# A change to a kernel

A Trainium2 kernel in raw Bass for eight cores. Each change is traced through the code before it is run; then its result is given, and at the end why.

## The kernel

This version passes the check below. Parts that the changes do not touch are left out, as marked.

~~~python
import math
from contextlib import ExitStack
import concourse.bass as bass
from concourse import mybir
F32 = mybir.dt.float32
F32R = mybir.dt.float32r
F16 = mybir.dt.float16
I32 = mybir.dt.int32
ALU = mybir.AluOpType
ACT = mybir.ActivationFunctionType
AX = mybir.AxisListType
CORES = 8
P = 128
CHUNK = 512
# ... lines 15 to 17 left out
CONTEXT = 361
GUESS_SCALE = -0.5 * math.log(2.0) / 2 ** 23
GUESS_BIAS = 0.5 * math.log(2.0) * (127 - 0.043)
def xattn_moe_program(nc, head, ck_in, w_qv, w_moe, out):
    N, D = out.shape
    _, KT, CW = ck_in.shape
    M = CONTEXT
    E = (head.shape[1] - D - P) // KT
    UNITS = w_moe.shape[0]
    CHUNKS = UNITS // 3
    FE = CHUNKS * CHUNK // E
    FT = CHUNK // P
    H = 32
    HD = D // H
    HV = HD + 1
    MT = [(r, min(P, M - r)) for r in range(0, M, P)]
# ... lines 34 to 60 stand in the diff
    order.append((CHUNKS - 1, 2))
    unit_at = {unit: u for u, unit in enumerate(order)}
    with ExitStack() as ctx:
        def sem(name):
            return ctx.enter_context(nc.semaphore(name))
        def tensors(stack):
            return (lambda name, shape, dt=F32: stack.enter_context(nc.sbuf_tensor(name, shape, dt)),
                    lambda name, shape, dt=F32: stack.enter_context(nc.psum_tensor(name, shape, dt)))
        sb, _ = tensors(ctx)
        head_sb = sb("head_sb", [P, D + P + KT * E])
        x_in_sb, id32 = head_sb[0:N, 0:D], head_sb[:, D:D + P]
        gate_w = head_sb[:, D + P:].rearrange("p (k e) -> p k e", k=KT)
        id16 = sb("id16", [P, P], F16)
        x1 = sb("x1", [N, D])
# ... lines 75 to 104 stand in the diff
        q_stack = sb("q_stack", [N, H, 4, HD], F16)
        k_stack = [sb(f"k_stack{i}", [P, H, 4, HD], F16) for i in range(2)]
        kn = [sb(f"kn{i}", [P, D]) for i in range(3)]
        xt = sb("xt", [P, KT, N])
        stats_x, mv_x, rstd_xb = sb("stats_x", [N, 6]), sb("mv_x", [N, 2]), sb("rstd_xb", [N, 2])
        sq = [sb(f"sq{i}", [P, H, HV]) for i in range(2)]
        ms, guess, rinv = [sb(name, [P, len(ITEMS), H]) for name in ("ms", "guess", "rinv")]
        nt = [sb(f"nt{i}", [P, len(ITEMS), H]) for i in range(3)]
        proj_bytes = nc.sbuf_base - proj_base
        proj.close()
        sb, _ = tensors(ctx)
        parts += [[sb(f"w_hi{i}", [P, KT, CHUNK], F32R), sb(f"w_lo{i}", [P, KT, CHUNK], F32R)] for i in (4, 5)]
        att = ExitStack()
# ... lines 118 to 135 stand in the diff
        a_parts = [[sb(f"a_hi{i}", [P, FT, N], F32R), sb(f"a_lo{i}", [P, FT, N], F32R)] for i in range(2)]
        silu_g = [sb(f"silu_g{i}", [N, CHUNK]) for i in range(2)]
        act = [sb(f"act{i}", [N, CHUNK]) for i in range(2)]
        tail = ExitStack()
        _, ps = tensors(tail)
        ps("later_g_bank", [P, 2, 512])
        ht_bank = ps("ht_bank", [P, 2, 512])
        tail.close()
        _, ps = tensors(ctx)
        g_bank = ps("g_bank", [P, 2, 512])
        u_bank = ps("u_bank", [P, 2, 512])
        y_bank = ps("y_bank", [P, 512])
        lg_bank = ps("lg_bank", [P, 512])
        at_bank = ps("at_bank", [P, 2, 512])
        head_in = sem("head_in")
        ck_landed, wq_in, wv_in = [sem(f"ck_landed{k}") for k in range(KT)], [sem(f"wq_in{i}") for i in range(2)], [sem(f"wv_in{i}") for i in range(2)]
        raw_in = [sem(f"raw_in{i}") for i in range(RAW_ALL)]
        consts, id16_made, table_loaded = sem("consts"), sem("id16_made"), sem("table_loaded")
# ... lines 154 to 167 stand in the diff
        lg_done, lg_made, negm_made, pexp_made = sem("lg_done"), sem("lg_made"), sem("negm_made"), sem("pexp_made")
        gate_step, rest_made, cw_made = sem("gate_step"), sem("rest_made"), sem("cw_made")
        hi_made, hi_made_dve, lo_made = sem("hi_made"), sem("hi_made_dve"), sem("lo_made")
        g_done, u_done, d_done = sem("g_done"), sem("u_done"), sem("d_done")
        silu_made, act_made = sem("silu_made"), sem("act_made")
        at_done, a_hi_made, a_lo_made = sem("at_done"), sem("a_hi_made"), sem("a_lo_made")
        y_done, y_made, out_written = sem("y_done"), sem("y_made"), sem("out_written")
        block = ctx.enter_context(nc.Block())
        def wait(eng, semaphore, value):
            if value > 0:
                eng.wait_ge(semaphore, value)
        def carry_wait():
            nc.vector.memset(carrier[:, :], 0.0)
        def raw_index(u):
            if u < FIRST_LATER:
                return u % RAW
            n = (u - FIRST_LATER) % RAW_ALL
            return RAW + n if n < RAW_LATER else (FIRST_LATER + n - RAW_LATER) % RAW
        def raw_before(u):
            return max((n for n in range(u) if raw_index(n) == raw_index(u)), default=None)
        def wait_raw(eng, u):
            eng.wait_ge(raw_in[raw_index(u)], 16 * sum(raw_index(n) == raw_index(u) for n in range(u + 1)))
        def part(u, which):
            return parts[SLOT_ORDER[u % SLOTS]][which]
        def slot_free(eng, u):
# ... lines 193 to 203 stand in the diff
            pairs = slice(8 * r, 8 * r + 8)
            if ITEMS[p][0] == "k":
                r0 = MT[ITEMS[p][1]][0]
# ... lines 207 to 222 stand in the diff
            return (lg_bank[0:N, 0:D // 2], g_bank[0:N, CHUNKS % 2, 0:D // 2])[i]
        def segments(j):
            cuts = sorted({0, CHUNK} | {e * FE - j * CHUNK for e in range(E) if 0 < e * FE - j * CHUNK < CHUNK})
            return [(a, b, (j * CHUNK + a) // FE) for a, b in zip(cuts, cuts[1:])]
        @block.sync
        def _(sp):
            sp.dma_start(head_sb[:, :], head).then_inc(head_in, 16)
            for i in range(2):
                ks = slice(i * KT // 2, (i + 1) * KT // 2)
                sp.dma_start(w_q[:, ks, :], w_qv[0][:, ks, :]).then_inc(wq_in[i], 16)
            for k in range(KT):
                sp.dma_start(ck[:, k, :], ck_in[:, k, :]).then_inc(ck_landed[k], 16)
            for i in range(2):
                ks = slice(i * KT // 2, (i + 1) * KT // 2)
                sp.dma_start(w_v[:, ks, :], w_qv[1][:, ks, :]).then_inc(wv_in[i], 16)
            for u, (j, which) in enumerate(order):
                i, before = raw_index(u), raw_before(u)
                if before is not None:
                    sp.wait_ge(lo_made, before + 1)
                elif i >= RAW:
                    sp.wait_ge(scores_done, STEPS)
                elif i == RAW_V:
                    sp.wait_ge(wv_lo_made, 2)
# ... lines 246 to 252 stand in the diff
                sp.wait_ge(y_made, i + 1)
                sp.dma_start(out[:, cols], x1[:, cols]).then_inc(out_written, 16)
            sp.wait_ge(out_written, 2 * 16)
        @block.gpsimd
        def _(pool):
            nc.gpsimd.memset(minus_half[:, :], -0.5).then_inc(consts, 1)
            nc.gpsimd.memset(guess_bias[:, :], GUESS_BIAS).then_inc(consts, 1)
            nc.gpsimd.memset(ms[:, :, :], 1.0).then_inc(consts, 1)
            for i in range(2):
                nc.gpsimd.memset(sq[i][:, :, HD:HV], RMS_EPS).then_inc(consts, 1)
            pool.wait_ge(consts, 2)
            def layer_scale(rstd_b, var_made, scale_made):
# ... lines 265 to 278 stand in the diff
            nc.scalar.activation(neg_m[:, :], guess_bias[0:N, :], ACT.Exp).then_inc(table_loaded, 1)
            sc.wait_ge(table_loaded, 1)
            def split_hi(u):
                wait_raw(sc, u)
                slot_free(sc, u)
                nc.scalar.activation(part(u, 0)[:, :, :], raw[raw_index(u)][:, :, :], ACT.Copy).then_inc(hi_made, 1)
            def squares(p):
                rows = ROWS[p]
                sc.wait_ge(kq_done, p + 1)
                wait(sc, sums_made, p - 1)
                if p == 0:
                    sc.wait_ge(consts, CONSTS_SQ)
                nc.scalar.activation(sq[p % 2][0:rows, :, 0:HD], projected(p).rearrange("p (h d) -> p h d", d=HD),
                                     ACT.Square, scale=float(HD) ** -0.5).then_inc(sq_made, 1)
            def rsqrt_guess(b):
                items = slice(BATCHES[b].start, BATCHES[b].stop)
# ... lines 295 to 309 stand in the diff
                    last = nc.scalar.activation(dst, src, ACT.Copy)
                last.then_inc(evacuated[r], 1)
            def copy_v(t):
                rows = MT[t][1]
                sc.wait_ge(v_done, t + 1)
# ... lines 315 to 365 stand in the diff
                ks = slice(i * KT // 2, (i + 1) * KT // 2)
                nc.scalar.activation(h_parts[0][:, ks, :].rearrange("p k t -> p (k t)"), ht_bank[:, i, 0:KT // 2 * N],
                                     ACT.Copy).then_inc(h_hi_made, 1)
            for i in range(2):
                ks = slice(i * KT // 2, (i + 1) * KT // 2)
                sc.wait_ge(h_lo_made, i + 1)
                nc.scalar.activation(ht[:, ks, :].rearrange("p k t -> p (k t)"), ht_bank[:, i, 0:KT // 2 * N], ACT.Copy).then_inc(ht_made, 1)
            split_hi(4)
            sc.wait_ge(negm_made, 1)
            nc.scalar.activation(pexp[:, :], lg[:, :], ACT.Exp, bias=neg_m[:, :], accum_out=pinv[:, 0:1]).then_inc(pexp_made, 1)
            def act_hi(j):
                sc.wait_ge(at_done, j + 1)
                if j >= 2:
                    sc.wait_ge(d_done, j - 1)
                nc.scalar.activation(a_parts[j % 2][0][:, :, :].rearrange("p k t -> p (k t)"), at_bank[:, j % 2, 0:FT * N],
                                     ACT.Copy).then_inc(a_hi_made, 1)
            sc.wait_ge(rstd_h, 1)
# ... lines 383 to 395 left out
        def _(dve):
# ... lines 397 to 404 left out
            def sums(p):
                rows = ROWS[p]
                dve.wait_ge(sq_made, p + 1)
                if p == 0:
                    dve.wait_ge(consts, CONSTS_SQ)
                nc.vector.tensor_reduce(ms[0:rows, p, :], sq[p % 2][0:rows, :, :], AX.X, ALU.add).then_inc(sums_made, 1)
            def newton_steps(b):
# ... lines 412 to 414 left out
                wait(dve, rinv_made, b)
                nc.vector.tensor_tensor(nt[0][:, items, :], v, y, ALU.mult).then_inc(newton, 1)
                dve.wait_ge(newton, done + 1)
                nc.vector.scalar_tensor_tensor(nt[1][:, items, :], nt[0][:, items, :], -0.5, y, ALU.mult, ALU.mult).then_inc(newton, 1)
                dve.wait_ge(newton, done + 2)
                nc.vector.scalar_tensor_tensor(nt[2][:, items, :], nt[1][:, items, :], 1.5, y, ALU.add, ALU.mult).then_inc(newton, 1)
                dve.wait_ge(newton, done + 3)
                y = nt[2][:, items, :]
                nc.vector.tensor_tensor(nt[0][:, items, :], v, y, ALU.mult).then_inc(newton, 1)
                dve.wait_ge(newton, done + 4)
                nc.vector.scalar_tensor_tensor(nt[1][:, items, :], nt[0][:, items, :], -0.5, y, ALU.mult, ALU.mult).then_inc(newton, 1)
                dve.wait_ge(newton, done + 5)
                nc.vector.scalar_tensor_tensor(rinv[:, items, :], nt[1][:, items, :], 1.5, y, ALU.add, ALU.mult).then_inc(rinv_made, 1)
            def normed(p):
                rows = ROWS[p]
                wait(dve, p_lo_made, p - 2)
                dve.wait_ge(rinv_made, [p in items for items in BATCHES].index(True) + 1)
# ... lines 432 to 449 stand in the diff
                    last = nc.vector.tensor_copy(dst, src)
                last.then_inc(evacuated[r], 1)
            def outputs(b):
# ... lines 453 to 460 stand in the diff
                                        o_inv[:, heads].unsqueeze(2).broadcast_to([N, len(groups) * GH, HD]), ALU.mult).then_inc(o_normed, 1)
                dve.wait_ge(o_normed, b + 1)
# ... lines 463 to 472 stand in the diff
                nc.vector.tensor_tensor(wv_parts[1][:, ks, :], w_v[:, ks, :], wv_parts[0][:, ks, :].bitcast(F32),
                                        ALU.subtract).then_inc(wv_lo_made, 1)
            nc.vector.memset(warm[:, :], 0.0).then_inc(warm_made, 1)
            nc.vector.memset(carrier[:, :], 0.0)
            dve.wait_ge(head_in, 16)
            nc.vector.bn_stats(stats_x[:, :], x_in_sb).then_inc(bn_x, 1)
            dve.wait_ge(bn_x, 1)
            carry_wait()
            nc.vector.bn_aggr(mv_x[:, :], stats_x[:, :]).then_inc(bn_x, 1)
            dve.wait_ge(bn_x, 2)
            nc.vector.tensor_scalar(rstd_xb[:, 0:1], mv_x[:, 1:2], LN_EPS, None, ALU.add).then_inc(var_x, 1)
            dve.wait_ge(rstd_x, 1)
# ... lines 485 to 525 stand in the diff
            nc.vector.tensor_scalar(rstd_hb[:, 0:1], mv_h[:, 1:2], LN_EPS, None, ALU.add).then_inc(var_h, 1)
            for i in range(2):
                dve.wait_ge(h_hi_made, i + 1)
                ks = slice(i * KT // 2, (i + 1) * KT // 2)
                nc.vector.tensor_tensor(h_parts[1][:, ks, :].rearrange("p k t -> p (k t)"), ht_bank[:, i, 0:KT // 2 * N],
                                        h_parts[0][:, ks, :].bitcast(F32).rearrange("p k t -> p (k t)"), ALU.subtract).then_inc(h_lo_made, 1)
            split_lo(3)
            dve.wait_ge(lg_done, 1)
            dve.wait_ge(rstd_h, 1)
            nc.vector.tensor_scalar(lg[:, :], lg_bank[0:N, 0:E], rstd_hb[:, 1:2], None, ALU.mult).then_inc(lg_made, 1)
# ... lines 536 to 539 left out
            nc.vector.tensor_scalar(neg_m[:, :], top_l[:, 0:1], -1.0, None, ALU.mult).then_inc(negm_made, 1)
# ... lines 541 to 543 left out
            dve.wait_ge(consts, CONSTS_TOP)
# ... lines 545 to 558 left out
            def act_lo(j):
                dve.wait_ge(a_hi_made, j + 1)
                a = a_parts[j % 2]
                nc.vector.tensor_tensor(a[1][:, :, :].rearrange("p k t -> p (k t)"), at_bank[:, j % 2, 0:FT * N],
                                        a[0][:, :, :].bitcast(F32).rearrange("p k t -> p (k t)"), ALU.subtract).then_inc(a_lo_made, 1)
            ahead = 4
            for j in range(CHUNKS):
                before = range(ahead, min(ahead + 1, UNITS))
                after = range(before.stop, min(before.stop + (2 if j > 0 else 1), UNITS))
# ... lines 568 to 574 left out
                wait(dve, at_done, j - 1)
                for a, b, e in segments(j):
                    last = nc.vector.scalar_tensor_tensor(act[j % 2][:, a:b], u_bank[0:N, j % 2, a:b], cw[:, e:e + 1],
                                                          silu_g[j % 2][:, a:b], ALU.mult, ALU.mult)
                last.then_inc(act_made, 1)
                for u in after:
                    split_lo(u)
# ... lines 582 to 588 stand in the diff
                nc.vector.tensor_tensor(x1[:, cols], x1[:, cols], last_y(i), ALU.add).then_inc(y_made, 1)
        @block.tensor
        def _(pe):
            def project_q():
                pe.wait_ge(xt_made, 1)
                for k in range(KT):
# ... lines 595 to 615 stand in the diff
            def stack_transposes(p):
                rows = ROWS[p]
                if ITEMS[p][0] == "q":
                    pe.wait_ge(p_lo_made, p + 1)
                else:
                    pe.wait_ge(k_doubled, ITEMS[p][1] + 1)
                for r in range(2):
                    wait(pe, evacuated[r], p)
                    for a in range(8):
                        h = 2 * (8 * r + a)
                        pair = stack(p)[0:rows, h:h + 2, :, :].rearrange("p h s d -> p (h s d)")
# ... lines 627 to 693 stand in the diff
                    k = i * KT // 2 + n
                    last = nc.tensor.transpose(ht_bank[:, i, n * N:(n + 1) * N], xhat[:, k * P:(k + 1) * P], id32[0:N, 0:N])
                last.then_inc(ht_done, 1)
            def gate_logits():
                pe.wait_ge(ht_made, 2)
                for k in range(KT):
                    last = nc.tensor.matmul(lg_bank[0:N, 0:E], ht[:, k, :], gate_w[:, k, :], start=(k == 0), stop=(k == KT - 1))
                last.then_inc(lg_done, 1)
            def hidden(j, which, bank, done):
                u = unit_at[(j, which)]
                pe.wait_ge(lo_made, u + 1)
                for i in range(2):
                    ks = range(i * KT // 2, (i + 1) * KT // 2)
                    if (j, which) == (0, 0):
                        pe.wait_ge(h_hi_made, i + 1)
                    for n, (a, b) in enumerate(CASES):
                        if (j, which) == (0, 0) and a == 1:
                            pe.wait_ge(h_lo_made, i + 1)
                        for k in ks:
                            last = nc.tensor.matmul(bank[0:N, j % 2, :], h_parts[a][:, k, :], part(u, b)[:, k, :],
# ... lines 714 to 717 left out
            def act_transposes(j):
                pe.wait_ge(act_made, j + 1)
                wait(pe, a_lo_made, j - 1)
                for f in range(FT):
                    last = nc.tensor.transpose(at_bank[:, j % 2, f * N:(f + 1) * N], act[j % 2][:, f * P:(f + 1) * P], id32[0:N, 0:N])
                last.then_inc(at_done, 1)
            def down(j, fs=range(FT)):
# ... lines 725 to 727 left out
                for f in fs:
                    for n, (a, b) in enumerate(CASES):
                        last = nc.tensor.matmul(y_bank[0:N, :], a_parts[j % 2][a][:, f, :], part(u, b)[:, f, :],
# ... lines 731 to 749 left out
            for i in range(2):
                for f in range(FT):
                    for n, (a, b) in enumerate(CASES):
                        last = nc.tensor.matmul(last_y(i), a_parts[(CHUNKS - 1) % 2][a][:, f, :],
# ... lines 754 to 756 left out
def kernel(x, ctx_2048, L0_xattn_Wq, L0_xattn_Wk, L0_xattn_Wv, L0_ffn_gate_w, L0_ffn_w_gate, L0_ffn_w_up, L0_ffn_w_down):
# ... lines 758 to 760 left out
    B, N, D = x.shape
    M = ctx_2048.shape[1]
    E, F, _ = L0_ffn_w_gate.shape
    KT, CHUNKS = D // P, E * F // CHUNK
# ... lines 765 to 769 left out
    keys = np.broadcast_to(k_major(kv[0::2]), (B, P, KT, D))
    ck = np.concatenate([keys, ctx_t, np.zeros((B, P, KT, -(D + M) % P), np.float32)], axis=3)
    tokens = np.concatenate([np.asarray(x), np.zeros((B, P - N, D), np.float32)], axis=1)
    consts = np.concatenate([np.eye(P, dtype=np.float32), k_major(L0_ffn_gate_w).reshape(P, KT * E)], axis=1)
# ... lines 774 to 788 left out
~~~

## The check

Each version is built for the chip and then run in the instruction-level simulator with its race detector on. The run must end, and the outputs must be finite and agree with the reference within bounds. A version can fail by a data race, a semaphore race, a deadlock, NaN or inf, wrong values, a read of memory that it has not written, or a refusal by the build. The simulator fills memory that was never written with NaN and refuses most reads of bytes that still belong to an earlier tile.

## Change 1, to the kernel above

~~~diff
--- before.py
+++ after.py
@@ -34,27 +34,29 @@
     MTS = len(MT)
     PAIRS = H // 2
     GH = 4
+    QUAD = 32
     HG = H // GH
-    STEP = [(g, t) for t in range(MTS) for g in range(4)]
-    STEP += [(g, t) for g in range(4, HG) for t in range(MTS)]
+    STEP = [((0, 1), 0), ((2, 3), 0), ((4, 5), 0), ((6, 7), 0), ((0, 1), 1), ((2, 3), 1)]
+    STEP += [((0, 1), 2), ((2, 3), 2), ((4, 5), 1), ((4, 5), 2), ((6, 7), 1), ((6, 7), 2)]
     STEPS = len(STEP)
-    LAST_STEP = [STEP.index((g, MTS - 1)) for g in range(HG)]
-    SB, PR = 3, 5
-    OUT_GROUPS = [range(0, 4), range(4, 6), range(6, 7), range(7, HG)]
+    PAIR = 2
+    OUT_GROUPS = [(0, 1, 2, 3), (4, 5), (6, 7)]
+    OUTS = len(OUT_GROUPS)
+    LAST_STEP = [max(s for s, (gs, _) in enumerate(STEP) if gs[0] in groups) for groups in OUT_GROUPS]
+    SB, PR, ACCS = 2, 3, 4
     ITEMS = [("q", 0), ("k", 0), ("k", 1), ("k", 2)]
-    KQ_BANK = [3, 0, 1, 2]
     BATCHES = [range(0, 1), range(1, 2), range(2, 4)]
     ROWS = [N if kind == "q" else MT[t][1] for kind, t in ITEMS]
     CASES = [(0, 0), (0, 1), (1, 0)]
     RAW, RAW_LATER = 7, 2
-    RAW_CK, RAW_Q, RAW_V = 3, 5, 6
+    RAW_Q, RAW_V, RAW_CK = 3, 4, 5
     RAW_ALL = RAW + RAW_LATER
     FIRST_LATER = 10
-    SLOT_ORDER = [3, 4, 5, 0, 1, 2]
+    SLOT_ORDER = [2, 3, 4, 5, 0, 1]
     SLOTS = len(SLOT_ORDER)
-    SLOT_Q, SLOTS_PROJ = 3, (4, 5)
+    SLOTS_SPLIT, SLOTS_PROJ = (0, 1), (4, 5)
     HI_ON_DVE = (0, 1, 2)
-    assert D == KT * P == CHUNK and MTS == 3 and UNITS * CHUNK == 3 * E * FE and FT == KT and 4 * GH * HV <= CHUNK
+    assert D == KT * P == CHUNK and MTS == 3 and UNITS * CHUNK == 3 * E * FE and FT == KT and GH * QUAD == P and HV <= QUAD
     order = []
     for j in range(CHUNKS):
         order += [(j, 0), (j, 1)] + ([(j - 1, 2)] if j else [])
@@ -75,30 +77,29 @@
         xhat = sb("xhat", [N, D])
         ht = sb("ht", [P, KT, N])
         h_parts = [sb("h_hi", [P, KT, N], F32R), sb("h_lo", [P, KT, N], F32R)]
-        stats_h, mv_h, rstd_hb = sb("stats_h", [N, len(OUT_GROUPS), 6]), sb("mv_h", [N, 2]), sb("rstd_hb", [N, 2])
+        stats_h, mv_h, rstd_hb = sb("stats_h", [N, OUTS, 6]), sb("mv_h", [N, 2]), sb("rstd_hb", [N, 2])
         top_l, top_s = sb("top_l", [N, 8]), sb("top_s", [N, 8])
         neg_m, pinv = sb("neg_m", [N, 1]), sb("pinv", [N, 2])
         sc_ext = sb("sc_ext", [N, E + 2])
         minus_half, guess_bias = sb("minus_half", [P, 1]), sb("guess_bias", [P, 1])
         warm = sb("warm", [P, 512], F16)
         carrier = sb("carrier", [1, 1])
-        raw = [sb(f"raw{i}", [P, KT, CHUNK]) for i in range(RAW_CK)]
+        raw = [sb(f"raw{i}", [P, KT, CHUNK]) for i in range(RAW_Q)]
         staging = ExitStack()
         sb, _ = tensors(staging)
+        w_q, w_v = sb("w_q", [P, KT, D]), sb("w_v", [P, KT, D])
         ck = sb("ck", [P, KT, CW])
-        sb("ck_left", [P, 2 * KT * CHUNK - KT * CW])
-        w_q, w_v = sb("w_q", [P, KT, D]), sb("w_v", [P, KT, D])
         staging.close()
         sb, _ = tensors(ctx)
-        raw += [sb(f"raw{i}", [P, KT, CHUNK]) for i in range(RAW_CK, RAW)]
+        raw += [sb(f"raw{i}", [P, KT, CHUNK]) for i in range(RAW_Q, RAW)]
         split = ExitStack()
         sb, _ = tensors(split)
         wv_parts = [sb("wv_hi", [P, KT, D], F32R), sb("wv_lo", [P, KT, D], F32R)]
-        ck_parts = [sb("ck_hi", [P, KT, CW], F32R), sb("ck_lo", [P, KT, CW], F32R)]
+        c_parts = [sb("c_hi", [P, KT, M + M % 2], F32R), sb("c_lo", [P, KT, M + M % 2], F32R)]
         split.close()
         sb, _ = tensors(ctx)
         parts = [[sb(f"w_hi{i}", [P, KT, CHUNK], F32R), sb(f"w_lo{i}", [P, KT, CHUNK], F32R)] for i in range(4)]
-        probs = [sb(f"probs{i}", [P, GH * N]) for i in range(PR)]
+        probs = [sb(f"probs{i}", [P, PAIR, GH * N]) for i in range(PR)]
         lg, pexp, cw, rest = sb("lg", [N, E]), sb("pexp", [N, E]), sb("cw", [N, E]), sb("rest", [N, E + 2])
         proj_base, proj = nc.sbuf_base, ExitStack()
         sb, _ = tensors(proj)
@@ -118,18 +119,18 @@
         sb, ps = tensors(att)
         k_t = sb("k_t", [P, PAIRS, M], F16)
         q_blk = sb("q_blk", [P, PAIRS, 2 * N], F16)
-        v_ext = sb("v_ext", [P, MTS, H * HV])
+        v_ext = sb("v_ext", [P, MTS, H * HV + QUAD - HV])
+        o_t = sb("o_t", [P, HG, N])
         o_inv = sb("o_inv", [N, H])
-        kq_bank = ps("kq_bank", [P, 4, 512])
+        k0_bank, v0_bank = ps("k0_bank", [P, 512]), ps("v0_bank", [P, 512])
+        k1_bank, k2_bank = ps("k1_bank", [P, 512]), ps("k2_bank", [P, 512])
+        q_bank, v1_bank = ps("q_bank", [P, 512]), ps("v1_bank", [P, 512])
         tr_bank = [ps(f"tr_bank{i}", [P, 8 * P], F16) for i in range(2)]
-        v_bank = ps("v_bank", [P, 2, 512])
         att.close()
         banks = ExitStack()
         _, ps = tensors(banks)
-        s_bank = ps("s_bank", [P, SB, 512])
-        o_last = ps("o_last", [P, 512])
-        ps("tr_left", [P, 512])
-        o_bank = ps("o_bank", [P, 3, 512])
+        s_bank = ps("s_bank", [P, SB * PAIR, 512])
+        acc_bank = ps("acc_bank", [P, ACCS, 512])
         banks.close()
         sb, ps = tensors(ctx)
         raw += [sb(f"raw{i}", [P, KT, CHUNK]) for i in range(RAW, RAW_ALL)]
@@ -154,14 +155,15 @@
         bn_x, var_x, rstd_x, xn_made = sem("bn_x"), sem("var_x"), sem("rstd_x"), sem("xn_made")
         xt_done, xt_made = sem("xt_done"), sem("xt_made")
         kq_done, v_done = sem("kq_done"), sem("v_done")
-        ck_hi_made, ck_lo_made = sem("ck_hi_made"), sem("ck_lo_made")
+        c_hi_made, c_lo_made = sem("c_hi_made"), sem("c_lo_made")
         wv_hi_made, wv_lo_made = sem("wv_hi_made"), sem("wv_lo_made")
         warm_made, sq_made, sums_made = sem("warm_made"), sem("sq_made"), sem("sums_made")
         guess_made, newton = sem("guess_made"), sem("newton")
-        rinv_made, kn_made, p_hi_made, p_lo_made = sem("rinv_made"), sem("kn_made"), sem("p_hi_made"), sem("p_lo_made")
+        rinv_made, kn_made, q_hi_made, k_hi_made, p_lo_made = sem("rinv_made"), sem("kn_made"), sem("q_hi_made"), sem("k_hi_made"), sem("p_lo_made")
         tr_done, k_doubled = sem("tr_done"), sem("k_doubled")
         evacuated = [sem(f"evacuated{r}") for r in range(2)]
         v_copied, scores_done, probs_made, pv_done = sem("v_copied"), sem("scores_done"), sem("probs_made"), sem("pv_done")
+        acc_copied, o_done = sem("acc_copied"), sem("o_done")
         o_inv_made, o_normed, x1_made = sem("o_inv_made"), sem("o_normed"), sem("x1_made")
         bn_h, var_h, rstd_h, hn_made = sem("bn_h"), sem("var_h"), sem("rstd_h"), sem("hn_made")
         ht_done, ht_made, h_hi_made, h_lo_made = sem("ht_done"), sem("ht_made"), sem("h_hi_made"), sem("h_lo_made")
@@ -193,11 +195,9 @@
             if u >= SLOTS:
                 j, which = order[u - SLOTS]
                 eng.wait_ge((g_done, u_done, d_done)[which], j + 1)
-            elif SLOT_ORDER[u] == SLOT_Q:
-                eng.wait_ge(kq_done, len(ITEMS))
             elif SLOT_ORDER[u] in SLOTS_PROJ:
                 eng.wait_ge(tr_done, 2 * len(ITEMS))
-            else:
+            elif SLOT_ORDER[u] in SLOTS_SPLIT:
                 eng.wait_ge(v_done, MTS)
         def turned(p, r):
             rows, src = ROWS[p], tr_bank[r][:, :].rearrange("p (a t) -> p a t", a=8)
@@ -207,16 +207,16 @@
                 return [(k_t[:, pairs, r0:r0 + rows], src[:, :, 0:rows])]
             return [(q_blk[64 * h:64 * h + 64, pairs, h * N:(h + 1) * N], src[64 * h:64 * h + 64, :, 0:N]) for h in range(2)]
         def v_product(t):
-            bank = v_bank[:, t, :] if t < 2 else kq_bank[:, KQ_BANK[0], :]
-            return bank[0:MT[t][1], :]
+            return (v0_bank, v1_bank, q_bank)[t][0:MT[t][1], :]
+        def projected(p):
+            return (q_bank, k0_bank, k1_bank, k2_bank)[p][0:ROWS[p], :]
         def stack(p):
             return q_stack if ITEMS[p][0] == "q" else k_stack[ITEMS[p][1] % 2]
-        def out_group(g):
-            return [g in groups for groups in OUT_GROUPS].index(True)
-        def o_sums(b):
-            return (o_bank[0:N, 1, :], o_bank[0:N, 2, :], o_bank[0:N, 0, :], o_last[0:N, :])[b]
-        def projected(p):
-            return kq_bank[0:ROWS[p], KQ_BANK[p], :]
+        def sums_of(g):
+            b = [g in groups for groups in OUT_GROUPS].index(True)
+            return acc_bank[:, (1, 0, 3)[b], :], (g - OUT_GROUPS[b][0]) * N
+        def turned_sums(b):
+            return acc_bank[0:N, (2, 1, 2)[b], 0:len(OUT_GROUPS[b]) * P]
         def hi_count(u):
             return sum((n in HI_ON_DVE) == (u in HI_ON_DVE) for n in range(u + 1))
         def last_y(i):
@@ -246,7 +246,8 @@
                 elif i == RAW_Q:
                     sp.wait_ge(kq_done, 1)
                 elif i >= RAW_CK:
-                    sp.wait_ge(ck_lo_made, KT)
+                    sp.wait_ge(kq_done, len(ITEMS))
+                    sp.wait_ge(c_lo_made, 2)
                 sp.dma_start(raw[i][:, :, :], w_moe[3 * j + which]).then_inc(raw_in[i], 16)
             for i in range(2):
                 cols = slice(i * D // 2, (i + 1) * D // 2)
@@ -265,14 +266,15 @@
                 pool.wait_ge(var_made, 1)
                 nc.gpsimd.tensor_tensor(rstd_b[:, 1:2], rstd_b[:, 0:1], minus_half[0:N, 0:1], ALU.pow).then_inc(scale_made, 1)
             nc.gpsimd.memset(q_blk[:, :, :], 0.0).then_inc(consts, 1)
-            nc.gpsimd.memset(v_ext[:, :, :].rearrange("p t (h v) -> p t h v", v=HV)[:, :, :, HD:HV], 1.0).then_inc(consts, 1)
+            nc.gpsimd.memset(v_ext[:, :, 0:H * HV].rearrange("p t (h v) -> p t h v", v=HV)[:, :, :, HD:HV], 1.0).then_inc(consts, 1)
+            nc.gpsimd.memset(v_ext[:, :, H * HV:], 0.0).then_inc(consts, 1)
             nc.gpsimd.memset(sc_ext[:, E:E + 1], -1.0).then_inc(consts, 1)
             nc.gpsimd.memset(sc_ext[:, E + 1:E + 2], -2.0).then_inc(consts, 1)
             nc.gpsimd.memset(top_s[:, TOP_K:TOP_K + 1], -1.0).then_inc(consts, 1)
             nc.gpsimd.memset(top_s[:, TOP_K + 1:8], -2.0).then_inc(consts, 1)
             layer_scale(rstd_xb, var_x, rstd_x)
             layer_scale(rstd_hb, var_h, rstd_h)
-        CONSTS_SQ, CONSTS_Q, CONSTS_V, CONSTS_TOP = 5, 6, 7, 11
+        CONSTS_SQ, CONSTS_Q, CONSTS_V, CONSTS_TOP = 5, 6, 8, 12
         @block.scalar
         def _(sc):
             sc.wait_ge(consts, 2)
@@ -295,15 +297,10 @@
                 sc.wait_ge(sums_made, items.stop)
                 nc.scalar.activation(guess[:, items, :], ms[:, items, :].bitcast(I32), ACT.Exp, scale=GUESS_SCALE,
                                      bias=guess_bias[:, :]).then_inc(guess_made, 1)
-            def part_hi(p):
-                rows = ROWS[p]
-                sc.wait_ge(kn_made, p + 1)
-                dst, src = stack(p)[0:rows, :, 0, :], kn[p % 3][0:rows, :].rearrange("p (h d) -> p h d", d=HD)
-                if ITEMS[p][0] == "q":
-                    dst, src = stack(p)[0:rows, :, 0:2, :], src.unsqueeze(2).broadcast_to([rows, H, 2, HD])
-                elif ITEMS[p][1] == 2:
-                    sc.wait_ge(tr_done, 2 * ITEMS.index(("k", 0)) + 2)
-                nc.scalar.activation(dst, src, ACT.Copy).then_inc(p_hi_made, 1)
+            def query_hi():
+                sc.wait_ge(kn_made, 1)
+                nc.scalar.activation(q_stack[:, :, 0:2, :], kn[0][0:N, :].rearrange("p (h d) -> p h d", d=HD).unsqueeze(2).broadcast_to([N, H, 2, HD]),
+                                     ACT.Copy).then_inc(q_hi_made, 1)
             def evacuate(p, r):
                 sc.wait_ge(tr_done, 2 * p + r + 1)
                 for dst, src in turned(p, r):
@@ -315,51 +312,59 @@
                 nc.scalar.activation(v_ext[0:rows, t, 0:H * HV].rearrange("p (h v) -> p h v", v=HV)[:, :, 0:HD], v_product(t).rearrange("p (h d) -> p h d", d=HD),
                                      ACT.Copy).then_inc(v_copied, 1)
             def exps(s):
-                rows = MT[STEP[s][1]][1]
+                rows, at = MT[STEP[s][1]][1], s % SB * PAIR
                 sc.wait_ge(scores_done, s + 1)
                 wait(sc, pv_done, s - PR + 1)
-                nc.scalar.activation(probs[s % PR][0:rows, :], s_bank[0:rows, s % SB, 0:GH * N], ACT.Exp,
+                nc.scalar.activation(probs[s % PR][0:rows, :, :], s_bank[0:rows, at:at + PAIR, 0:GH * N], ACT.Exp,
                                      scale=float(HD) ** -0.5).then_inc(probs_made, 1)
-            def context_keys_hi(k):
-                sc.wait_ge(ck_landed[k], 16)
-                nc.scalar.activation(ck_parts[0][:, k, :], ck[:, k, :], ACT.Copy).then_inc(ck_hi_made, 1)
+            def copy_acc(b):
+                sc.wait_ge(pv_done, LAST_STEP[b] + 1)
+                groups = OUT_GROUPS[b]
+                bank, at = sums_of(groups[0])
+                nc.scalar.activation(o_t[:, groups[0]:groups[-1] + 1, :].rearrange("p g t -> p (g t)"), bank[:, at:at + len(groups) * N],
+                                     ACT.Copy).then_inc(acc_copied, 1)
+            def context_hi(i):
+                ks = slice(i * KT // 2, (i + 1) * KT // 2)
+                for k in range(i * KT // 2, (i + 1) * KT // 2):
+                    sc.wait_ge(ck_landed[k], 16)
+                nc.scalar.activation(c_parts[0][:, ks, :], ck[:, ks, D:D + M + M % 2], ACT.Copy).then_inc(c_hi_made, 1)
             def value_weights_hi(i):
                 ks = slice(i * KT // 2, (i + 1) * KT // 2)
                 sc.wait_ge(wv_in[i], 16)
                 nc.scalar.activation(wv_parts[0][:, ks, :], w_v[:, ks, :], ACT.Copy).then_inc(wv_hi_made, 1)
             sc.wait_ge(xt_done, 1)
-            nc.scalar.activation(xt[:, :, :].rearrange("p k t -> p (k t)"), v_bank[:, 0, 0:KT * N], ACT.Copy).then_inc(xt_made, 1)
-            context_keys_hi(0)
-            context_keys_hi(1)
+            nc.scalar.activation(xt[:, :, :].rearrange("p k t -> p (k t)"), v0_bank[:, 0:KT * N], ACT.Copy).then_inc(xt_made, 1)
             squares(0)
-            context_keys_hi(2)
+            context_hi(0)
             rsqrt_guess(0)
-            context_keys_hi(3)
-            part_hi(0)
+            context_hi(1)
+            query_hi()
+            squares(1)
             value_weights_hi(0)
+            rsqrt_guess(1)
             value_weights_hi(1)
-            squares(1)
             squares(2)
-            rsqrt_guess(1)
+            sc.wait_ge(consts, CONSTS_Q)
+            evacuate(0, 0)
+            evacuate(0, 1)
             squares(3)
-            part_hi(1)
             rsqrt_guess(2)
             copy_v(0)
-            sc.wait_ge(consts, CONSTS_Q)
-            evacuate(0, 1)
-            part_hi(2)
-            part_hi(3)
             evacuate(1, 1)
             exps(0)
             copy_v(1)
             exps(1)
             evacuate(2, 1)
             exps(2)
+            exps(3)
             copy_v(2)
-            exps(3)
             evacuate(3, 1)
             for s in range(4, STEPS):
                 exps(s)
+                for b in range(OUTS - 1):
+                    if s == LAST_STEP[b] + 2:
+                        copy_acc(b)
+            copy_acc(OUTS - 1)
             split_hi(3)
             for i in range(2):
                 sc.wait_ge(ht_done, i + 1)
@@ -432,18 +437,22 @@
                 nc.vector.tensor_tensor(kn[p % 3][0:rows, :].rearrange("p (h d) -> p h d", d=HD),
                                         projected(p).rearrange("p (h d) -> p h d", d=HD),
                                         rinv[0:rows, p, :].unsqueeze(2).broadcast_to([rows, H, HD]), ALU.mult).then_inc(kn_made, 1)
-            def part_lo(p):
-                rows = ROWS[p]
-                dve.wait_ge(p_hi_made, p + 1)
+            def query_lo():
+                dve.wait_ge(q_hi_made, 1)
+                nc.vector.tensor_tensor(q_stack[:, :, 2:4, :], kn[0][0:N, :].rearrange("p (h d) -> p h d", d=HD).unsqueeze(2).broadcast_to([N, H, 2, HD]),
+                                        q_stack[:, :, 0:2, :], ALU.subtract).then_inc(p_lo_made, 1)
+            def key_parts(p):
+                rows, t = ROWS[p], ITEMS[p][1]
                 src = kn[p % 3][0:rows, :].rearrange("p (h d) -> p h d", d=HD)
-                if ITEMS[p][0] == "q":
-                    nc.vector.tensor_tensor(stack(p)[0:rows, :, 2:4, :], src.unsqueeze(2).broadcast_to([rows, H, 2, HD]),
-                                            stack(p)[0:rows, :, 0:2, :], ALU.subtract).then_inc(p_lo_made, 1)
-                else:
-                    nc.vector.tensor_tensor(stack(p)[0:rows, :, 1, :], src, stack(p)[0:rows, :, 0, :], ALU.subtract).then_inc(p_lo_made, 1)
-                    dve.wait_ge(p_lo_made, p + 1)
-                    nc.vector.tensor_copy(stack(p)[0:rows, :, 2:4, :].rearrange("p h s d -> p h (s d)"),
-                                          stack(p)[0:rows, :, 0:2, :].rearrange("p h s d -> p h (s d)")).then_inc(k_doubled, 1)
+                dve.wait_ge(kn_made, p + 1)
+                if t == 2:
+                    dve.wait_ge(tr_done, 2 * ITEMS.index(("k", 0)) + 2)
+                nc.vector.tensor_copy(stack(p)[0:rows, :, 0, :], src).then_inc(k_hi_made, 1)
+                dve.wait_ge(k_hi_made, t + 1)
+                nc.vector.tensor_tensor(stack(p)[0:rows, :, 1, :], src, stack(p)[0:rows, :, 0, :], ALU.subtract).then_inc(p_lo_made, 1)
+                dve.wait_ge(p_lo_made, p + 1)
+                nc.vector.tensor_copy(stack(p)[0:rows, :, 2:4, :].rearrange("p h s d -> p h (s d)"),
+                                      stack(p)[0:rows, :, 0:2, :].rearrange("p h s d -> p h (s d)")).then_inc(k_doubled, 1)
             def evacuate(p, r):
                 dve.wait_ge(tr_done, 2 * p + r + 1)
                 for dst, src in turned(p, r):
@@ -453,8 +462,8 @@
                 groups = OUT_GROUPS[b]
                 heads = slice(groups[0] * GH, (groups[-1] + 1) * GH)
                 cols = slice(heads.start * HD, heads.stop * HD)
-                dve.wait_ge(pv_done, LAST_STEP[groups[-1]] + 1)
-                acc = o_sums(b)[:, 0:(heads.stop - heads.start) * HV].rearrange("p (h v) -> p h v", v=HV)
+                dve.wait_ge(o_done, b + 1)
+                acc = turned_sums(b).rearrange("p (h v) -> p h v", v=QUAD)
                 nc.vector.reciprocal(o_inv[:, heads].unsqueeze(2), acc[:, :, HD:HV]).then_inc(o_inv_made, 1)
                 dve.wait_ge(o_inv_made, b + 1)
                 nc.vector.tensor_tensor(x1[:, cols].rearrange("p (h d) -> p h d", d=HD), acc[:, :, 0:HD],
@@ -463,10 +472,11 @@
                 nc.vector.tensor_tensor(x1[:, cols], x1[:, cols], x_in_sb[:, cols], ALU.add).then_inc(x1_made, 1)
                 dve.wait_ge(x1_made, b + 1)
                 nc.vector.bn_stats(stats_h[:, b, :], x1[:, cols]).then_inc(bn_h, 1)
-            def context_keys_lo(k):
-                dve.wait_ge(ck_hi_made, k + 1)
-                nc.vector.tensor_tensor(ck_parts[1][:, k, :], ck[:, k, :], ck_parts[0][:, k, :].bitcast(F32),
-                                        ALU.subtract).then_inc(ck_lo_made, 1)
+            def context_lo(i):
+                ks = slice(i * KT // 2, (i + 1) * KT // 2)
+                dve.wait_ge(c_hi_made, i + 1)
+                nc.vector.tensor_tensor(c_parts[1][:, ks, :], ck[:, ks, D:D + M + M % 2], c_parts[0][:, ks, :].bitcast(F32),
+                                        ALU.subtract).then_inc(c_lo_made, 1)
             def value_weights_lo(i):
                 ks = slice(i * KT // 2, (i + 1) * KT // 2)
                 dve.wait_ge(wv_hi_made, i + 1)
@@ -485,41 +495,38 @@
             nc.vector.tensor_scalar(xhat[:, :], x_in_sb, mv_x[:, 0:1], rstd_xb[:, 1:2],
                                     ALU.subtract, ALU.mult).then_inc(xn_made, 1)
             nc.vector.tensor_copy(id16[:, :], id32).then_inc(id16_made, 1)
-            context_keys_lo(0)
-            context_keys_lo(1)
             sums(0)
-            context_keys_lo(2)
             newton_steps(0)
-            context_keys_lo(3)
             normed(0)
-            part_lo(0)
+            context_lo(0)
+            context_lo(1)
+            query_lo()
+            sums(1)
             value_weights_lo(0)
-            value_weights_lo(1)
-            sums(1)
             newton_steps(1)
             normed(1)
+            key_parts(1)
+            value_weights_lo(1)
             sums(2)
             sums(3)
-            part_lo(1)
             newton_steps(2)
             dve.wait_ge(consts, CONSTS_Q)
-            evacuate(0, 0)
+            evacuate(1, 0)
             normed(2)
             normed(3)
-            evacuate(1, 0)
-            part_lo(2)
-            part_lo(3)
+            key_parts(2)
+            key_parts(3)
             evacuate(2, 0)
             evacuate(3, 0)
             for u in HI_ON_DVE:
                 split_hi(u)
                 split_lo(u)
-            for b in range(len(OUT_GROUPS)):
+            for b in range(OUTS):
                 outputs(b)
-            dve.wait_ge(bn_h, len(OUT_GROUPS))
+            dve.wait_ge(bn_h, OUTS)
             carry_wait()
             nc.vector.bn_aggr(mv_h[:, :], stats_h[:, :, :].rearrange("p b s -> p (b s)")).then_inc(bn_h, 1)
-            dve.wait_ge(bn_h, len(OUT_GROUPS) + 1)
+            dve.wait_ge(bn_h, OUTS + 1)
             for i in range(2):
                 cols = slice(i * D // 2, (i + 1) * D // 2)
                 nc.vector.tensor_scalar(xhat[:, cols], x1[:, cols], mv_h[:, 0:1], None, ALU.subtract).then_inc(hn_made, 1)
@@ -582,7 +589,7 @@
             act_lo(CHUNKS - 1)
             dve.wait_ge(d_done, CHUNKS - 1)
             nc.vector.tensor_tensor(x1[:, :], x1[:, :], y_bank[0:N, :], ALU.add).then_inc(x1_made, 1)
-            dve.wait_ge(x1_made, len(OUT_GROUPS) + 1)
+            dve.wait_ge(x1_made, OUTS + 1)
             for i in range(2):
                 cols = slice(i * D // 2, (i + 1) * D // 2)
                 dve.wait_ge(y_done, i + 1)
@@ -595,21 +602,21 @@
                     pe.wait_ge(wq_in[2 * k // KT], 16)
                     last = nc.tensor.matmul(projected(0), xt[:, k, :], w_q[:, k, :], start=(k == 0), stop=(k == KT - 1))
                 last.then_inc(kq_done, 1)
-            def project_k(k, t):
+            def project_k(t, ks=range(KT)):
                 p = ITEMS.index(("k", t))
                 keys = slice(D + MT[t][0], D + MT[t][0] + MT[t][1])
-                pe.wait_ge(ck_lo_made, k + 1)
-                for n, (a, b) in enumerate(CASES):
-                    last = nc.tensor.matmul(projected(p), ck_parts[a][:, k, keys], ck_parts[b][:, k, 0:D],
-                                            start=(k == 0 and n == 0), stop=(k == KT - 1 and n == 2))
-                if k == KT - 1:
+                for k in ks:
+                    pe.wait_ge(ck_landed[k], 16)
+                    last = nc.tensor.matmul(projected(p), ck[:, k, keys], ck[:, k, 0:D], start=(k == 0), stop=(k == KT - 1))
+                if ks[-1] == KT - 1:
                     last.then_inc(kq_done, 1)
             def project_v(t, ks=range(KT)):
-                keys = slice(D + MT[t][0], D + MT[t][0] + MT[t][1])
+                r0, rows = MT[t]
                 for k in ks:
+                    pe.wait_ge(c_lo_made, 2 * k // KT + 1)
                     pe.wait_ge(wv_lo_made, 2 * k // KT + 1)
                     for n, (a, b) in enumerate(CASES):
-                        last = nc.tensor.matmul(v_product(t), ck_parts[a][:, k, keys], wv_parts[b][:, k, :],
+                        last = nc.tensor.matmul(v_product(t), c_parts[a][:, k, r0:r0 + rows], wv_parts[b][:, k, :],
                                                 start=(k == 0 and n == 0), stop=(k == KT - 1 and n == 2))
                 if ks[-1] == KT - 1:
                     last.then_inc(v_done, 1)
@@ -627,67 +634,89 @@
                         last = nc.tensor.transpose(tr_bank[r][:, a * P:a * P + rows], pair, id16[0:rows, 0:rows])
                     last.then_inc(tr_done, 1)
             def scores(s):
-                g, t = STEP[s]
+                gs, t = STEP[s]
                 r0, rows = MT[t]
-                if s < SB:
-                    pe.wait_ge(kn_made, KQ_BANK.index(s) + 1)
-                if g == 0:
+                if s == 0:
+                    pe.wait_ge(kn_made, 2)
+                    pe.wait_ge(v_copied, 1)
+                elif s == 1:
+                    pe.wait_ge(kn_made, len(ITEMS))
+                if gs[0] == 0:
                     for r in range(2):
                         pe.wait_ge(evacuated[r], ITEMS.index(("k", t)) + 1)
                 wait(pe, probs_made, s - SB + 1)
-                for a in range(GH // 2):
-                    pair = GH // 2 * g + a
-                    last = nc.tensor.matmul(s_bank[0:rows, s % SB, a * 2 * N:(a + 1) * 2 * N], k_t[:, pair, r0:r0 + rows],
-                                            q_blk[:, pair, :], start=True, stop=True)
+                for n, g in enumerate(gs):
+                    for a in range(GH // 2):
+                        pair = GH // 2 * g + a
+                        last = nc.tensor.matmul(s_bank[0:rows, s % SB * PAIR + n, a * 2 * N:(a + 1) * 2 * N], k_t[:, pair, r0:r0 + rows],
+                                                q_blk[:, pair, :], start=True, stop=True)
                 last.then_inc(scores_done, 1)
             def values(s):
-                g, t = STEP[s]
+                gs, t = STEP[s]
                 rows = MT[t][1]
-                b = out_group(g)
-                first = OUT_GROUPS[b][0]
                 pe.wait_ge(probs_made, s + 1)
-                if g == 0:
-                    pe.wait_ge(v_copied, t + 1)
-                for i in range(GH):
-                    col, at = (g * GH + i) * HV, ((g - first) * GH + i) * HV
-                    last = nc.tensor.matmul(o_sums(b)[:, at:at + HV], probs[s % PR][0:rows, i * N:(i + 1) * N],
-                                            v_ext[0:rows, t, col:col + HV], start=((g, t, i) == (first, 0, 0)),
-                                            stop=(t == MTS - 1), skip_group_check=True)
+                pe.wait_ge(v_copied, max(t + 1, 2 if gs[0] < 4 else 3))
+                if gs[0] == 6 and t == 0:
+                    pe.wait_ge(evacuated[1], len(ITEMS))
+                for n, g in enumerate(gs):
+                    bank, at = sums_of(g)
+                    for i in range(GH):
+                        col = (g * GH + i) * HV
+                        last = nc.tensor.matmul(bank[i * QUAD:(i + 1) * QUAD, at:at + N], v_ext[0:rows, t, col:col + QUAD],
+                                                probs[s % PR][0:rows, n, i * N:(i + 1) * N], start=(at == 0 and t == 0),
+                                                stop=(t == MTS - 1), skip_group_check=True)
                 last.then_inc(pv_done, 1)
-            def keep_warm(n):
+            def turn(b):
+                pe.wait_ge(acc_copied, b + 1)
+                wait(pe, o_normed, b - 1)
+                if b == 0:
+                    pe.wait_ge(evacuated[0], len(ITEMS))
+                for n, g in enumerate(OUT_GROUPS[b]):
+                    last = nc.tensor.transpose(turned_sums(b)[:, n * P:(n + 1) * P], o_t[:, g, :], id32)
+                last.then_inc(o_done, 1)
+            def keep_warm(n, bank):
                 pe.wait_ge(warm_made, 1)
                 for _ in range(n):
-                    nc.tensor.matmul(at_bank[:, 1, :], warm[:, 0:P], warm[:, :], start=True, stop=True)
-            keep_warm(16)
+                    nc.tensor.matmul(bank, warm[:, 0:P], warm[:, :], start=True, stop=True)
+            keep_warm(16, at_bank[:, 1, :])
             pe.wait_ge(xn_made, 1)
             pe.wait_ge(head_in, 16)
             for k in range(KT):
-                last = nc.tensor.transpose(v_bank[:, 0, k * N:(k + 1) * N], xhat[:, k * P:(k + 1) * P], id32[0:N, 0:N])
+                last = nc.tensor.transpose(v0_bank[:, k * N:(k + 1) * N], xhat[:, k * P:(k + 1) * P], id32[0:N, 0:N])
             last.then_inc(xt_done, 1)
             project_q()
-            for k in range(KT):
-                for t in range(MTS):
-                    project_k(k, t)
+            project_k(0, range(2))
+            project_k(1, range(2))
+            project_k(0, range(2, KT))
+            project_k(1, range(2, KT))
             pe.wait_ge(id16_made, 1)
             stack_transposes(0)
+            project_k(2)
             project_v(0)
+            stack_transposes(1)
             project_v(1)
-            stack_transposes(1)
-            project_v(2, range(KT // 2))
             pe.wait_ge(consts, CONSTS_V)
             scores(0)
+            project_v(2, range(1))
+            stack_transposes(2)
             scores(1)
-            project_v(2, range(KT // 2, KT))
-            stack_transposes(2)
+            values(0)
+            project_v(2, range(1, 2))
             scores(2)
-            for s in range(STEPS):
+            stack_transposes(3)
+            values(1)
+            scores(3)
+            project_v(2, range(2, KT))
+            scores(4)
+            for s in range(2, STEPS):
                 values(s)
-                if s + SB < STEPS:
-                    scores(s + SB)
-                if s == 2:
-                    stack_transposes(3)
-            pe.wait_ge(o_normed, 2)
-            keep_warm(8)
+                if s + 3 < STEPS:
+                    scores(s + 3)
+                for b in range(OUTS - 1):
+                    if s == LAST_STEP[b] + 2:
+                        turn(b)
+            turn(OUTS - 1)
+            keep_warm(8, g_bank[:, 1, :])
             for i in range(2):
                 pe.wait_ge(hn_made, i + 1)
                 for n in range(KT // 2):
~~~

### Trace

1. Hunks in order.
- Constants: 12 two-group STEPs, OUT_GROUPS of 3, LAST_STEP per output, SB=2, PR=3, ACCS=4; RAW_Q/V/CK = 3/4/5; SLOT_ORDER [2,3,4,5,0,1].
- SBUF: stats_h; staging w_q, w_v, ck; c_parts replaces ck_parts; probs [P,2,4N].
- att: v_ext widened by 15 columns, o_t added; PSUM banks renamed; s_bank 4 banks, acc_bank 4 banks.
- Semaphores c_hi/c_lo, q_hi/k_hi, acc_copied, o_done.
- slot_free, v_product, projected, sums_of, turned_sums.
- SP: wait for raw5 and raw6. Pool: one more memset, CONSTS_V 8, CONSTS_TOP 12.
- ACT: query_hi, paired exps, copy_acc, context_hi, new order.
- DVE: query_lo, key_parts, outputs from transposed sums, new order.
- PE: direct fp32 project_k, transposed values, turn, keep_warm with a bank argument, new order.

2. Bank map. att gives k0=0, v0=1, k1=2, k2=3, q=4, v1=5, tr0=6, tr1=7. The second stack gives s_bank 0–3, acc_bank 4–7. Later: g 0–1, ht/u 2–3, y 4, lg 5, at 6–7. Eight banks in each view.

3. Staging. CW = 873+23 = 896, so ck takes 4·896·4 = 14336 bytes. w_q is 8192, w_v is 8192, total 30720, under raw3..6 at 32768. raw3 covers w_q (`kq_done, 1`), raw4 covers w_v (`wv_lo_made, 2`), raw5 and raw6 cover ck. ck is now read directly by PE for keys; `sp.wait_ge(kq_done, len(ITEMS))` covers q and all three key products, and `c_lo_made, 2` covers ACT and DVE reads. Closed.

4. Split region. wv_parts 16384 plus c_parts 2·4·362·4 = 11584 gives 27968 bytes. parts 0 and 1 span 32768; parts 2 and 3 start past that. Can slots 2 and 3 be written with no wait? They alias nothing in split, so u=0 and u=1 need none. u=2 and u=3 (slots 4, 5) wait `tr_done` 8; u=4 and u=5 (slots 0, 1) wait `v_done` 3. Closed.

5. att aliasing. k_t is 11552 bytes and q_blk is 64N, both unmoved. raw7 and raw8 (16384 bytes) wait only `scores_done, STEPS`. For N=64 v_ext starts at 15648, so raw8 covers its first 736 bytes, which are t=0, heads 0–10. For N=32 the cover reaches t=1 near head 8. PE issues scores(11) after values(8), and the Trainium skill's TensorE page says MATMULs finish in program order. Reads of those bytes end by steps 0–5. o_t, next in att, can only meet a_parts, silu_g or act, all written after rstd_h, which follows o_done and bn_h. Space grows by 16N bytes through probs (80N to 96N). N is not printed, so no total is formed; the growth is small.

6. Consts. Pool increments: minus_half 1, guess_bias 2, ms 3, sq 4–5, q_blk 6, v_ext ones 7, v_ext tail 8, then four more to 12. CONSTS_Q 6, CONSTS_V 8 and CONSTS_TOP 12 agree. ACT waits CONSTS_Q before writing q_blk in evacuate(0,·).

7. Queue start-up. PE: q, k0 and k1 products; stack_transposes(0) waits p_lo_made 1. ACT: squares(0), context_hi(0), rsqrt_guess(0) (sums_made 1), context_hi(1), query_hi (kn_made 1). DVE: sums(0), newton, normed(0), context_lo, query_lo (q_hi_made 1). No cycle. squares(1) needs kq_done 2, available before any stack transpose. sums(1), newton(1), normed(1), key_parts(1) follow. ACT evacuates p=0 on tr_done 1 and 2; PE then issues project_k(2), so squares(3) gets kq_done 4, and rsqrt_guess(2) gets sums_made 4.

8. Is evacuated[0], raised first by ACT and later by DVE, ambiguous? DVE evacuate(1,0) waits tr_done 3; stack_transposes(1) produced that only after `wait(pe, evacuated[r], p)` with p=1. The increments are ordered.

9. key_parts. k_hi_made 1,2,3 and p_lo_made 2,3,4 follow t+1 and p+1. p=3 reuses k_stack0 after tr_done 4. normed(3) reuses kn[0] after p_lo_made 1, and query_lo itself waited query_hi. Copy and subtraction are separated by waits. Operands start at partition 0, so no quadrant hazard arises.

10. Reuse of banks. scores(0) writes banks 0 and 1: `kn_made, 2` and `v_copied, 1` free k0 and v0. scores(1) writes 2 and 3 after kn_made 4; the squares reads precede through sums. project_v(2) enters q_bank after kn_made 2. values(0) enters bank 5 after v_copied 2. Groups 4,5 enter bank 4 after v_copied 3. Groups 6,7 enter bank 7 after v_copied 3 and evacuated[1] 4.

11. Loop waits. scores(2) waits probs_made 1; values(0) waits probs_made 1 and v_copied 2, where ACT runs exps(0), copy_v(1). stack(3) waits evacuated 3; ACT reaches evacuate(2,1) after exps(1), whose scores(1) is already issued. exps(3) waits pv_done 1. copy_v(2) gets v_done 3 before PE reaches values(2). scores(6) needs evacuated 4, from DVE evacuate(3,0) and ACT evacuate(3,1). Middle: exps(5) waits pv_done 3, and values(2) precedes scores(5). Last: scores(11) follows values(8) and waits probs_made 10; exps(11) waits pv_done 9. No cycle.

12. Accumulation. Output is 32 partitions at i·32 by N columns, from `v_ext[0:rows, t, col:col + QUAD]` and probs. Does omitting start for at=N lose or retain stale data? In step 0, g=0 gives start in each of four quadrants, clearing that whole bank × quadrant. g=1, 2, 3 find bits clear and overwrite at t=0; t=1, 2 add. The PSUM page states exactly this idiom for disjoint columns. g=4 and g=6 likewise come first in banks 4 and 7. Last column 31·17+32 = 559 equals the v_ext width. The 15 surplus columns are next-head values or zero tail, all written before use (copy_v covers all heads; CONSTS_V). At t=2 both operands use 105 rows.

13. Turn. LAST_STEP = 7, 9, 11. copy_acc(0) runs after exps(9), waits pv_done 8; copy_acc(1) after exps(11), waits 10; copy_acc(2) waits 12. PE turn(0) follows values(9), turn(1) values(11), turn(2) last. None waits on a later PE instruction. turn(0) writes bank 6 after evacuated[0] 4; turn(1) writes bank 5 after acc_copied 2 (copy_acc(0) included); turn(2) rewrites bank 6 after o_normed 1, which ends outputs(0)'s reads. Transposing [128,N] gives [N,128], heads at pitch 32; column 16 holds the denominator. All 128 partitions of o_t are written and finite.

14. Tail. keep_warm now writes bank 1; exps(10) read it, and PE saw probs_made 12 before values(11). Bank 5 (lg), banks 2–3 (ht) follow hn_made, after outputs(2). bn_h 3 then 4, x1_made 4 match OUTS. ACT exps spans two banks; the Advanced page allows multi-bank reads.

15. Weighing. No cycle, uncovered overwrite, stale bit or unwritten read appears. The riskiest access is turn(2) rewriting bank 6, closed by `wait(pe, o_normed, b - 1)`; next is values' column-placed output, consistent with the start-partition rule. Residual doubt lies in builder limits on fp32 column tiles and the unsummed space. The forecast is a pass.

Verdict before the run: it passes the check (chance of passing: 84 in 100).

### Result

The version passed the check. It also gave the right result on a Trainium2 chip.

## Why change 1 passed

A near version failed with a data race:

~~~text
PsumBankConflict: PSUM bank conflict (core 0): Activation READ(acc_bank) and the earlier PE WRITE(acc_bank) both use PSUM bank 5, partitions 0-31, and nothing orders them: the earlier instruction is PE instruction #237 and engine Activation is only synchronized with PE instructions through #228.
Prior Instruction I-1070 :  PE Matmult out=[dt.float32@acc_bank_set+812:[[1024, 32], [1, 100]]] in=[dt.float32@probs1_set+400:[[800, 105], [1, 100]], dt.float32@v_ext_set+1322:[[1677, 105], [1, 32]]] start_tensor_calc=False stop_tensor_calc=True tile_size=(128, 32) tile_position=(0, 0) 
[cut]
~~~

From that version to this one (the hunks that bear on the fault; 3 others are left out):

~~~diff
--- before.py
+++ after.py
@@ -41,7 +41,8 @@
     STEPS = len(STEP)
     PAIR = 2
-    OUTS = HG // PAIR
-    LAST_STEP = [max(s for s, (gs, _) in enumerate(STEP) if gs[0] == PAIR * b) for b in range(OUTS)]
-    SB, PR, OB = 2, 3, 2
+    OUT_GROUPS = [(0, 1, 2, 3), (4, 5), (6, 7)]
+    OUTS = len(OUT_GROUPS)
+    LAST_STEP = [max(s for s, (gs, _) in enumerate(STEP) if gs[0] in groups) for groups in OUT_GROUPS]
+    SB, PR, ACCS = 2, 3, 4
     ITEMS = [("q", 0), ("k", 0), ("k", 1), ("k", 2)]
     BATCHES = [range(0, 1), range(1, 2), range(2, 4)]
@@ -130,6 +131,5 @@
         _, ps = tensors(banks)
         s_bank = ps("s_bank", [P, SB * PAIR, 512])
-        acc_bank = ps("acc_bank", [P, 2, 512])
-        o_bank = ps("o_bank", [P, OB, 512])
+        acc_bank = ps("acc_bank", [P, ACCS, 512])
         banks.close()
         sb, ps = tensors(ctx)
@@ -214,5 +214,8 @@
             return q_stack if ITEMS[p][0] == "q" else k_stack[ITEMS[p][1] % 2]
         def sums_of(g):
-            return acc_bank[:, 1 - g // 4, :], (g % 4) * N
+            b = [g in groups for groups in OUT_GROUPS].index(True)
+            return acc_bank[:, (1, 0, 3)[b], :], (g - OUT_GROUPS[b][0]) * N
+        def turned_sums(b):
+            return acc_bank[0:N, (2, 1, 2)[b], 0:len(OUT_GROUPS[b]) * P]
         def hi_count(u):
             return sum((n in HI_ON_DVE) == (u in HI_ON_DVE) for n in range(u + 1))
@@ -317,6 +320,7 @@
             def copy_acc(b):
                 sc.wait_ge(pv_done, LAST_STEP[b] + 1)
-                bank, at = sums_of(PAIR * b)
-                nc.scalar.activation(o_t[:, PAIR * b:PAIR * (b + 1), :].rearrange("p g t -> p (g t)"), bank[:, at:at + PAIR * N],
+                groups = OUT_GROUPS[b]
+                bank, at = sums_of(groups[0])
+                nc.scalar.activation(o_t[:, groups[0]:groups[-1] + 1, :].rearrange("p g t -> p (g t)"), bank[:, at:at + len(groups) * N],
                                      ACT.Copy).then_inc(acc_copied, 1)
             def context_hi(i):
~~~

The easiest place to break is ACT's copy of the sums while PE still accumulates other groups. The PSUM skill page makes any two engines in one bank × quadrant collide, even on different columns; the message applies that rule.

In the near version, `1 - g // 4` put groups 0–3 in bank 5, but copies went by pairs. `copy_acc(0)` waited for step 6, pv_done 7. The blamed write has offset 812 = 512 + 300, so g = 3. Its v_ext offset is 1322 = 2·559 + 12·17, so t = 2, head 12. That is step 7, whose probs buffer is 7 % 3 = 1.

The instruction numbers fit: ACT knows PE through #228, the end of values(6); scores(9) adds four matmuls and group 2 four more, so #237 is group 3's first.

Now `OUT_GROUPS = [(0, 1, 2, 3), (4, 5), (6, 7)]` gives `LAST_STEP` 7, 9, 11, and `(1, 0, 3)[b]` gives each output's sums a bank of their own. `copy_acc(0)` waits pv_done 8, after the last values matmul into bank 5 (`turn(1)` writes that bank again only behind acc_copied 2); `copy_acc(1)` reads bank 4 while steps 10 and 11 write bank 7. Near groups 4–7 shared bank 4 likewise, a likely second conflict (not run).

The trace in hindsight. The forecast was right. Steps 10 and 13 hold the deciding facts: groups 4,5 in bank 4, groups 6,7 in bank 7, and pv_done waits 8, 10 and 12. The trace never joined them into the statement that no later values step writes a bank ACT is copying, and step 15 ranked turn(2)'s bank reuse first instead.

Step 5 rested on guessed N: the message's 100 columns give N = 100, so v_ext starts at 11552 + 6400 = 17952, past raw8's end at 16384, and raw7 and raw8 do not touch it. Probs growth is 1600 bytes. The result settles step 15's doubts about fp32 column tiles and space.

To carry over. When several accumulation groups are packed into one PSUM bank and another engine copies some of them out, check that its wait covers the last matmul into that bank × quadrant, not only the last into the copied columns, or that the later ones wait for the copy.
